# A change to a kernel

A Trainium2 kernel in raw Bass. Each change is traced through the code before it is run; then its result is given, and at the end why.

## The inputs

The reference program's inputs, by name, type and shape:

~~~text
L0_attn_x: float32 [8, 256, 256]
L0_attn_Wq: float32 [256, 2048]
L0_attn_Wk: float32 [256, 512]
L0_attn_Wv: float32 [256, 512]
L0_attn_Wo: float32 [2048, 256]
L0_attn_gq: float32 [128]
L0_attn_gk: float32 [128]
L0_ffn_gate_w: float32 [8, 256]
L0_ffn_w1: float32 [8, 176, 256]
L0_ffn_w2: float32 [8, 256, 176]
L0_ffn_w3: float32 [8, 176, 256]
L0_ffn_sw1: float32 [176, 256]
L0_ffn_sw2: float32 [256, 176]
L0_ffn_sw3: float32 [176, 256]
L0_ffn_expert_bias: float32 [8]
L0_c: float32 [8, 256]
L0_wmod: float32 [256, 1536]
L1_attn_w_q: float32 [128, 256]
L1_attn_w_k: float32 [128, 256]
L1_attn_w_v: float32 [128, 256]
L1_attn_w_o: float32 [256, 128]
L1_attn_gate: float32 [1]
L1_attn_M: float32 [128, 128]
L1_attn_z: float32 [128]
L1_ffn_norm_w: float32 [256]
L1_ffn_gate_w: float32 [16, 256]
L1_ffn_gate_b: float32 [16]
L1_ffn_w1: float32 [16, 512, 256]
L1_ffn_b1: float32 [16, 512]
L1_ffn_w2: float32 [16, 256, 256]
L1_ffn_b2: float32 [16, 256]
L1_c: float32 [8, 256]
L1_wmod: float32 [256, 1536]
~~~

## The kernel

This version passes the check below. Parts that the changes do not touch are left out, as marked.

~~~python
import numpy as np
import concourse.bass as bass
from concourse import mybir
from contextlib import ExitStack
ALU = mybir.AluOpType
ACT = mybir.ActivationFunctionType
AXX = mybir.AxisListType.X
F32 = mybir.dt.float32
BF16 = mybir.dt.bfloat16
U32 = mybir.dt.uint32
I32 = mybir.dt.int32
# ... lines 12 to 18 stand in the diff
    stage: name
    for name, stages in {
        "kv_on_pe": "k_mm v_mm k_t", "kv_on_dve": "k_var k_n k_out", "kv_on_act": "k_sq v_out",
        "rsqrt_on_pool": "ln_rs k_rs q_rs f_rs", "norm_on_dve": "ln_var ln_x",
        "mod_on_pe": "mod_mm modc_mm", "mod_on_dve": "silu mod_out mod_clamp mod_one modc_out",
        "route_on_pe": "f_t f_gate f_rank s_mm s_t", "route_on_act": "f_sq f_src f_ht f_hb f_gb f_sig f_exp s_tanh s_at",
# ... lines 25 to 31 stand in the diff
        "lin_on_pe": "qk_mm vv_mm ls_mm num o1_t wo1", "lin_on_dve": "el_min el_out ls_mask den o1", "lin_on_act": "el_exp vv_out o1_out",
        "res_on_dve": "res",
    }.items()
    for stage in stages.split()
}
ENGINE = {
    stage: (engine, float(weight))
    for engine, stages in {
        "PE": "n_mm .25 n_pre .2 n_sel .95 x_t .25 h_mm 1.8 y_mm .95 g_t .25 g_mm .95 h_t .45 k_mm 1.72 v_mm 1.72 k_t .45 mod_mm 1.72 modc_mm 3.6 f_t .45 f_gate .9 f_rank .4 s_mm 1.2 s_t .22 d_mm .3 d_t .5 d_y 2.7 "
              "p_t .33 scores .78 q_mm 1.73 q_ss .9 pv .65 wo .87 qk_mm 1.73 vv_mm .87 ls_mm .65 num .56 o1_t .22 wo1 .87",
        "ACT": "w_in 1.95 x_out .38 e_tanh .43 g_out .4 h_mod 1.05 k_sq 1.6 v_out .6 f_ht .62 f_hb .62 f_sig .2 f_sq .9 f_src .9 f_gb .6 f_exp .7 s_tanh .3 s_at .38 d_tanh .32 d_at .95 "
# ... lines 43 to 54 stand in the diff
        self.eng, self.passed = eng, {}
    def wait_ge(self, sem, value):
        if self.passed.get(sem.name, 0) < value:
            self.passed[sem.name] = value
            self.eng.wait_ge(sem, value)
class Chain:
    def __init__(self, sem):
        self.sem, self.n = sem, 0
    def up(self):
        self.n += 1
        return 1
class Plan:
# ... lines 67 to 69 left out
        self.free, self.held = list(POOLED), {}
        self.end.update({("in", load): t for load, t in LANDED.items()})
    def add(self, stage, *key, slot=0, by=1, bank=None, first=False, last=False):
        k = (stage, *key)
        sem = SIGNAL.get(stage, stage), slot
        n = self.count[sem] = self.count.get(sem, 0) + by
# ... lines 76 to 83 left out
    def chain(self, late, steps):
        self.chains.append([late, steps, next(steps), 0.0])
    def begin(self, c):
        late, steps, ask, ready = c
# ... lines 88 to 107 left out
    def run(self, until=None):
        while self.chains and (until is None or until not in self.end):
            best = None
            for c in self.chains:
                t, bank = self.begin(c)
                late = c[2].get("late", c[0])
# ... lines 114 to 138 left out
                self.chains.remove(c)
def do(stage, *key, **how):
    return {"do": (stage, *key), **how}
def lay_out():
    p = Plan()
    KV, LATE, EARLY, UNIT, FILL = 0.0, 0.0, 0.1, 0.1, 1.0
    def norm(k, b, *after):
        yield do("ln_var", k, b, after=after)
        yield do("ln_rs", k, b)
    def to_h(l, b, *after):
        yield from norm(2 * l, b, *after)
        yield do("ln_x", 2 * l, b, after=[("h_t", l, b - 1)] * (b > 0) + [("res", 1, b - 1)] * (l == 1 and b > 0))
# ... lines 151 to 176 left out
    def start_h():
        yield from to_h(0, 0, ("in", "x0"))
        for t in range(2):
            p.chain(KV, keys(0, t))
# ... lines 181 to 194 stand in the diff
            yield do("mod_out", l, n, bank=bk, last=True, after=[("mod_store", 0)] * l)
        for i in range(2):
            yield do("mod_clamp", l, i)
        yield do("mod_one", l)
        yield do("mod_store", l, slot=l, by=16)
# ... lines 200 to 208 stand in the diff
            yield from mod_rows(1)
    def queries():
# ... lines 211 to 237 left out
    def ffn0(b):
        prev = b > 0
# ... lines 240 to 258 left out
    def shared(b, i):
        bk = yield do("s_mm", b, i, first=True, after=[("f_ht", 0, b), ("in", "sw")] + [("s_x", b - 1, i)] * (b > 0))
        yield do("s_tanh", b, i, bank=bk)
        yield do("s_act", b, i, bank=bk, last=True)
        bk = yield do("s_t", b, i, first=True)
        yield do("s_at", b, i, bank=bk, last=True)
# ... lines 265 to 272 stand in the diff
        for e in range(r, 8, 2):
            room = [("d_t", b, 0, e // 4)] if i else [("d_t", b - 1, 1, e // 4)] * (b > 0)
# ... lines 275 to 281 left out
    def lin_attn(b):
# ... lines 283 to 300 left out
        f0 = yield do("wo1", b, first=True, after=[("bc", 1, b)])
        yield do("res", 1, b, bank=f0, last=True)
        p.chain(LATE, ffn1(b))
# ... lines 304 to 310 stand in the diff
        yield do("f_var", b)
        yield do("f_rs", b)
        yield do("f_src", b, after=[("f_send", 1, b - 1, 1, 3), ("f_t", 1, b - 1), ("g_t", b - 1)] * prev)
        yield do("f_gb", b, aside=True)
# ... lines 315 to 323 left out
        if b in (PART - 1, NB - 1):
            p.chain(LATE, spread(b // (NB - 1)))
        yield do("f_w", 1, b)
        p.chain(LATE, offsets(b))
# ... lines 328 to 334 stand in the diff
        bk = yield do("g_mm", b, first=True)
        yield do("g_add", b, bank=bk, last=True)
        yield do("f_gain", b, after=[("f_send", 1, b, 1, 3)] * (b == NB - 1))
        if b + 2 < NB:
            yield do("bc", 1, b + 2, slot=4 + b % 2, by=16, aside=True, after=[("f_gb", b)])
        yield do("f_x", b)
        yield do("store", b, by=16)
# ... lines 342 to 356 stand in the diff
        after = [("n_bi", 0), ("res", 0, NB - 1), ("store", PART - 1), ("f_send", 1, PART - 1, 1, 3)] + [("y_out", n - RINGS[0])] * (n >= RINGS[0])
        yield do("xb", n, slot=n % RINGS[0], by=16, after=after)
        if n + 1 < FIRST:
            p.chain(FILL, block(n + 1))
        yield do("x_t", n, bank=1, first=True, late=0.0, after=[("x_out", n - 1)] * (n > 0))
# ... lines 362 to 368 left out
        yield do("y_mm", n, bank=4 + n % 2, first=True, after=[("w2x", n)] + [("y_mm", n - 1)] * (n > 0))
        yield do("y_out", n, bank=4 + n % 2, last=True, after=[("y_add", n - 3)] * (n >= 3))
        yield do("y_add", n, slot=n % 2, by=16, after=[("y_add", n - 2)] * (n >= 2))
    def clamp(n):
        yield do("e_b", n, bank=2 + n % 2, last=True, after=[("e_a", n)] + [("y_mm", n - 3)] * (n >= 3))
    def weights_in():
        for n in range(FIRST):
            yield do("w_in", n, aside=True, after=[("w12",), ("n_bi", 0)] + [("h_mm", n - 2)] * (n >= 2))
    def weights_out():
        for n in range(FIRST):
            yield do("w2x", n, slot=n % 4, by=16, aside=True, after=[("n_bi", 0), ("res", 0, NB - 1)] + [("y_mm", n - 4)] * (n >= 4))
    def load_block(n):
        p.add("xb", n, slot=RINGS[0] + (n - FIRST) % RINGS[1], by=16)
    p.chain(KV, start_h())
    p.chain(KV, start())
    p.chain(LATE, fill())
# ... lines 385 to 423 left out
def build(nc, I, out):
    with ExitStack() as ctx:
# ... lines 426 to 433 left out
        own = {e: ctx.enter_context(nc.semaphore(f"{e}_own")) for e in ("dve", "act")}
        def done(stage, *key):
            slot, n = plan.value[(stage, *key)]
            return sems[slot], n
        def mine(stage, *key):
            return sems[plan.value[(stage, *key)][0]]
        bank = [ctx.enter_context(nc.psum_tensor(f"bank{i}", [128, 512], F32)) for i in range(8)]
# ... lines 441 to 447 stand in the diff
        BC = sb("BC", [128, 6, 1024])
        SC = sb("SC", [128, 10392])
# ... lines 450 to 458 left out
        def sc(a, n):
            return SC[:, a:a + n]
# ... lines 461 to 477 left out
        xnA = pair(RB[:, 4480:4992])
        resA = pair(RB[:, 4992:5504])
# ... lines 480 to 486 stand in the diff
        XB = (X[:, 0:12, :].rearrange("p t n -> p (t n)")[:, 0:530 * RINGS[0]].rearrange("p (r n) -> p r n", r=RINGS[0]),
              RC[:, 0:530 * RINGS[1]].rearrange("p (r n) -> p r n", r=RINGS[1]))
        F0, LA, F1 = 0, 5108, 7798
        hhT2 = tuple(sc(a, 512).rearrange("p (t c n) -> p t c n", t=2, c=2) for a in (F0, F1))
        xn2 = tuple(pair(sc(a + 512, 512)) for a in (F0, F1))
# ... lines 492 to 499 left out
        nw_ = free[:, 0:400], sc(F1, 400)
        h1, s1T, xnL = pair(sc(LA, 512)), pair(sc(LA + 1024, 512)), pair(sc(LA + 2178, 512))
        e1 = sc(LA + 512, 512)
# ... lines 503 to 509 stand in the diff
        mask1 = sb("mask1", [128, 384], BF16)
        onesf = sb("onesf", [128, 1])
# ... lines 512 to 551 left out
        zi = sb("zi", [1, 16], I32)
        bi = sb("bi", [1, 2, 2, 80], I32)
        def route(l):
            E, K = EXPERTS[l], TOPK[l]
            w = rt[:, l, :]
            v = {"w": w, "lg": pair(w[:, 8:8 + 2 * E]), "v8": pair(w[:, 40:56]), "ixf": pair(w[:, 56:72]), "gk": pair(w[:, 96:104]),
                 "dst": pair(w[:, 104:104 + 2 * K]), "pr": pair(w[:, 112:112 + 2 * E]), "sc": pair(w[:, 72:88]),
                 "oh": w[:, 144:144 + 2 * K * E].rearrange("p (t k e) -> p t k e", t=2, k=K),
                 "tmp": w[:, 272:272 + 2 * K * E].rearrange("p (t k e) -> p t k e", t=2, k=K), "Mj": Mj,
                 "xn": xn2[l], "hh": hh2[l], "hhT": hhT2[l]}
# ... lines 562 to 568 stand in the diff
        def table(i, n):
            part = n >= FIRST
            return bi[0:1, part, i, n - FIRST * part:n - FIRST * part + 1]
        def psum(stage, *key):
            return bank[plan.at[(stage, *key)]]
# ... lines 574 to 577 left out
        def modulate(eng, on, l, b):
            v = route(l)
            on.wait_ge(*done("ln_x", 2 * l + 1, b))
            on.wait_ge(*done("bc", l, b))
            if b:
                on.wait_ge(*(done("f_t", 0, b - 1) if l == 0 else done("f_x", b - 1)))
            eng.tensor_tensor(v["hh"], v["xn"], row(l, b, 512), ALU.mult).then_inc(mine("f_mul", l, b), 1)
        def shift(eng, on, l, b):
            v = route(l)
            on.wait_ge(*done("f_mul", l, b))
            eng.tensor_tensor(v["hh"], v["hh"], row(l, b, 256), ALU.add).then_inc(mine("f_add", l, b), 1)
# ... lines 589 to 596 left out
        def _(sp):
            on = Once(sp)
            sp.dma_start(cT[:, :, :, :].rearrange("p l c n -> p (l c n)"), I["cT"]).then_inc(L["cT"], 16)
            sp.dma_start(wmod[0][:, :, 0:512], wm[0][:, :, 0:512]).then_inc(L["wmA"], 16)
            sp.dma_start(Wk, I["L0_attn_Wk"].rearrange("(c p) n -> p c n", c=2)).then_inc(L["wk"], 16)
            sp.dma_start(Wv, I["L0_attn_Wv"].rearrange("(c p) n -> p c n", c=2)).then_inc(L["wv"], 16)
            sp.dma_start(Wq, I["L0_attn_Wq"].rearrange("(c p) n -> p c n", c=2)).then_inc(L["wq"], 16)
            sp.dma_start(X[:, 2:4, :], x_v[:, 2:4, :]).then_inc(L["x1"], 16)
            sp.dma_start(Wo, I["L0_attn_Wo"].rearrange("(h p) n -> p h n", p=128)).then_inc(L["wo"], 16)
            on.wait_ge(L["wq"], 16)
            for i in (2, 3, 4):
                lo, hi = x_part[i]
                sp.dma_start(X[:, lo:hi, :], x_v[:, lo:hi, :]).then_inc(L[f"x{i}"], 16)
            sp.dma_start(wmod[0][:, :, 512:1536], wm[0][:, :, 512:1536]).then_inc(L["wmB"], 16)
            sp.dma_start(wmod[1], wm[1]).then_inc(L["wm1"], 16)
            sp.dma_start(wqkv, I["wqkv"].rearrange("(c p) n -> p c n", c=2)).then_inc(L["small1"], 16)
            sp.dma_start(wo1, I["wo1"]).then_inc(L["small1"], 16)
            sp.dma_start(sw13[:, :, :], I["sw13"].rearrange("(c p) n -> p c n", c=2)).then_inc(L["sw"], 16)
            sp.dma_start(sw2[:, :, :], I["sw2"].rearrange("(c p) n -> p c n", c=2)).then_inc(L["sw"], 16)
            sp.dma_start(gw0[:, :, :].rearrange("p c n -> p (c n)"), I["gw0"]).then_inc(L["sw"], 16)
            sp.dma_start(gw1[:, :, :].rearrange("p c n -> p (c n)"), I["gw1"]).then_inc(L["small1"], 16)
            sp.dma_start(gb1[:, :], I["L1_ffn_gate_b"].rearrange("(a n) -> a n", a=1).broadcast_to([128, 16])).then_inc(L["small1"], 16)
            sp.dma_start(nw[:, :], I["nw"]).then_inc(L["small1"], 16)
            sp.dma_start(b1[:, :, :].rearrange("p j e -> p (j e)"), I["b1"]).then_inc(L["bias"], 16)
            sp.dma_start(b2[:, :], I["L1_ffn_b2"]).then_inc(L["bias"], 16)
            sp.dma_start(Mz[:, 0:128], I["L1_attn_M"]).then_inc(L["small1"], 16)
            sp.dma_start(Mz[:, 128:129], I["L1_attn_z"].rearrange("(p a) -> p a", a=1)).then_inc(L["small1"], 16)
            sp.dma_start(gat[:, 0:1], I["L1_attn_gate"].rearrange("(a n) -> a n", a=1).broadcast_to([128, 1])).then_inc(L["small1"], 16)
            def mod_store(l):
                on.wait_ge(*done("mod_one", l))
                sp.dma_start(modD[l], mrow[:, :]).then_inc(mine("mod_store", l), 16)
            def bc(l, b):
# ... lines 629 to 656 stand in the diff
                    for sent in sent_first():
                        on.wait_ge(*sent)
                    on.wait_ge(*done("store", PART - 1))
                    on.wait_ge(*done("res", 0, NB - 1))
                    on.wait_ge(*done("wo", NU - 1))
                    if n >= RINGS[0]:
# ... lines 663 to 669 stand in the diff
                    if n >= FIRST + RINGS[1]:
                        on.wait_ge(*done("y_out", n - RINGS[1]))
                r = sp.value_load(table(1, n), min_val=0, max_val=16 * REG)
                sp.dma_start(rows(n)[:, 0:ROW], xsD[bass.ds(r, 128), :]).then_inc(mine("xb", n), 16)
            def w2x(n):
                on.wait_ge(*done("n_bi", n >= FIRST))
                on.wait_ge(*done("res", 0, NB - 1))
                on.wait_ge(*done("wo", NU - 1))
# ... lines 678 to 680 left out
                sp.dma_start(W2[:, n % 4, :, :].rearrange("p c n -> p (c n)"), I["w2b"][bass.ds(r, 1), :, :].rearrange("a p n -> p (a n)")).then_inc(mine("w2x", n), 16)
            def w12():
                on.wait_ge(*done("wo", NU - 1))
                on.wait_ge(*done("res", 0, NB - 1))
                for q in range(4):
                    sp.dma_start(W1[:, 4 * q:4 * q + 4, :, :].rearrange("p e c n -> p (e c n)"), I["w1"][:, 4096 * q:4096 * q + 4096]).then_inc(mine("w12"), 16)
            def store(b):
# ... lines 688 to 694 stand in the diff
            on.wait_ge(*done("store", NB - 1))
            on.wait_ge(*done("merge"))
        @block.tensor
        def _(pe):
            on = Once(pe)
            def clear(*stage):
                held = plan.turn[stage]
                if held is not None:
                    on.wait_ge(*done(*held))
            def h_t(l, b):
                ps, x = psum("h_t", l, b), (xnA, xnL)[l]
                on.wait_ge(*done("ln_x", 2 * l, b))
# ... lines 707 to 744 left out
            def modc_mm(l):
# ... lines 746 to 751 left out
                m.then_inc(mine("modc_mm", l), 1)
            def f_t(l, b):
                v = route(l)
                on.wait_ge(*done("f_add" if l == 0 else "f_src", *((l, b) if l == 0 else (b,))))
# ... lines 756 to 834 left out
            def scores(u):
# ... lines 836 to 845 left out
                pe.matmul(diagonal, identb, triadd.unsqueeze(1).broadcast_to([128, 2, 128]), start=False, stop=True, skip_group_check=True).then_inc(mine("scores", u), 1)
# ... lines 847 to 855 left out
            def q_ss(p):
                on.wait_ge(*done("q_sq", p))
# ... lines 858 to 870 left out
            def wo(u):
# ... lines 872 to 900 left out
            def h_mm(n):
# ... lines 902 to 985 left out
        def _(act):
# ... lines 987 to 989 left out
            def silu_t(l):
# ... lines 991 to 994 left out
            def tables():
# ... lines 996 to 1053 left out
            def gate_t():
                on.wait_ge(L["small1"], 128)
                act.activation(gat[:, 1:2], gat[:, 0:1], ACT.Tanh, scale=0.5).then_inc(mine("gate_t"), 1)
            def f_sq(b):
# ... lines 1058 to 1072 left out
            def f_gb(b):
                on.wait_ge(*done("bc", 1, b))
                if b:
                    on.wait_ge(*done("f_send", 1, b - 1, 1, 3))
                act.activation(route(1)["src"][:, :, 273:529], row(1, b, 768), ACT.Copy, scale=0.5).then_inc(mine("f_gb", b), 1)
# ... lines 1078 to 1109 left out
            def f_sig(b):
                v = route(0)
                on.wait_ge(*done("f_gate", 0, b))
                act.activation(v["sc"], pair(psum("f_sig", b)[:, 0:16]), ACT.Tanh, scale=0.5).then_inc(mine("f_sig", b), 1)
# ... lines 1114 to 1125 left out
            def w_in(n):
                on.wait_ge(*done("n_bi", n >= FIRST))
                on.wait_ge(*done("w12"))
                on.wait_ge(L["small1"], 128)
                if n >= 2:
                    on.wait_ge(*done("h_mm", n - 2))
# ... lines 1132 to 1134 left out
                m.then_inc(mine("w_in", n), 1)
            def x_out(n):
                on.wait_ge(*done("x_t", n))
                if n >= 2:
                    on.wait_ge(*done("h_mm", n - 2))
# ... lines 1140 to 1153 left out
            def vv_out(b):
                on.wait_ge(*done("vv_mm", b))
                on.wait_ge(*done("ones_v"))
# ... lines 1157 to 1172 left out
        def _(dve):
            on, ch, ex = Once(dve), Chain(own["dve"]), {}
# ... lines 1175 to 1177 left out
            def silu(l):
                on.wait_ge(*done("silu_t", l))
# ... lines 1180 to 1182 left out
            def modc_out(l):
                on.wait_ge(*done("modc_mm", l))
                dve.tensor_copy(modT[:, l, 0:2, :], pair(psum("modc_out", l)[:, 0:16])).then_inc(ch.sem, ch.up())
                dve.tensor_scalar(modT[:, l, 2:4, :], pair(psum("modc_out", l)[:, 16:32]), 1.0, None, ALU.add).then_inc(mine("modc_out", l), 1)
            def mod_out(l, n):
                on.wait_ge(*done("mod_mm", l, n))
                if l == 1:
                    on.wait_ge(*done("mod_store", 0))
# ... lines 1191 to 1204 left out
            def ln_var(k, b):
# ... lines 1206 to 1208 left out
                elif k == 1:
                    on.wait_ge(*done("res", 0, b))
                elif k == 2:
                    on.wait_ge(*done("s_x", b, 1))
                else:
                    on.wait_ge(*done("res", 1, b))
# ... lines 1215 to 1221 left out
            def ln_x(k, b):
                j = 2 * b
                on.wait_ge(*done("ln_rs", k, b))
# ... lines 1225 to 1228 left out
                elif k == 2:
                    dst = xnL
                    on.wait_ge(*done("bc", 1, 0))
                    if b:
                        on.wait_ge(*done("h_t", 1, b - 1))
                        on.wait_ge(*done("res", 1, b - 1))
                else:
                    dst = xn2[k // 2]
                    if k == 3 and b == 0:
                        on.wait_ge(*done("zrow_store"))
                        on.wait_ge(*done("acc_zero"))
                        on.wait_ge(*done("bc", 1, 0))
                    if b:
                        on.wait_ge(*(done("f_mul", 0, b - 1) if k == 1 else done("f_sq", b - 1)))
                for t in range(2):
                    m = dve.tensor_scalar(dst[:, t, :], X[:, j + t, :], mv[:, j + t, 0:1], rs[:, j + t, 1:2], ALU.subtract, ALU.mult)
                m.then_inc(mine("ln_x", k, b), 1)
            def f_mul(l, b):
                if not (l == 0 and b < NB - 1):
                    modulate(dve, on, l, b)
            def f_add(l, b):
                if not (l == 0 and b < NB - 1):
                    shift(dve, on, l, b)
            def f_var(b):
                w = rt[:, 1, :]
                on.wait_ge(*done("f_sq", b))
                dve.tensor_scalar(w[:, 2:4], w[:, 0:2], 1.0 / 256, 1e-5, ALU.mult, ALU.add).then_inc(mine("f_var", b), 1)
            def f_top(l, b):
                v, E = route(l), EXPERTS[l]
                if l == 0:
                    on.wait_ge(*done("f_sig", b))
                    on.wait_ge(L["tables"], 112)
                    dve.tensor_scalar(v["sc"], v["sc"], 0.5, 0.5, ALU.mult, ALU.add).then_inc(ch.sem, ch.up())
                    on.wait_ge(ch.sem, ch.n)
                    dve.tensor_tensor(v["lg"], v["sc"], ebias[:, :].unsqueeze(1).broadcast_to([128, 2, E]), ALU.add).then_inc(ch.sem, ch.up())
                else:
                    on.wait_ge(*done("f_gate", l, b))
                    dve.tensor_tensor(v["lg"], pair(psum("f_top", l, b)[:, 0:2 * E]), gb1[:, :].unsqueeze(1).broadcast_to([128, 2, E]), ALU.add).then_inc(ch.sem, ch.up())
# ... lines 1267 to 1277 left out
            def f_hot(l, b):
# ... lines 1279 to 1282 left out
                on.wait_ge(L["tables"], 112)
                dve.tensor_tensor(v["oh"], iotaE[:, 0:E].unsqueeze(1).unsqueeze(1).broadcast_to([128, 2, K, E]),
                                  v["ixf"][:, :, 0:K].unsqueeze(3).broadcast_to([128, 2, K, E]), ALU.is_equal).then_inc(ch.sem, ch.up())
# ... lines 1286 to 1294 left out
            def f_gw(b):
# ... lines 1296 to 1300 left out
                dve.tensor_tensor(v["pr"], v["pr"], v["sc"], ALU.mult).then_inc(ch.sem, ch.up())
# ... lines 1302 to 1325 left out
            def f_w(l, b):
                v = route(l)
                on.wait_ge(*done("f_sum", l, b))
                dve.tensor_tensor(v["gk"], v["gk"], v["w"][:, 92:94].unsqueeze(2).broadcast_to([128, 2, 4]), ALU.mult).then_inc(ch.sem, ch.up())
# ... lines 1330 to 1333 left out
                dve.tensor_tensor(v["tmp"], v["oh"], v["gk"].unsqueeze(3).broadcast_to([128, 2, 4, 16]), ALU.mult).then_inc(ch.sem, ch.up())
                on.wait_ge(ch.sem, ch.n)
                dve.tensor_reduce(v["src"][:, :, 257:273], v["tmp"].rearrange("p t k e -> p t e k"), AXX, ALU.add).then_inc(mine("f_w", l, b), 1)
            def f_pos(l, b):
# ... lines 1338 to 1340 left out
                dve.tensor_tensor(v["pr"], pair(psum("f_pos", l, b)[:, 0:2 * E]), baseE[:, 0:E].unsqueeze(1).broadcast_to([128, 2, E]), ALU.add).then_inc(ch.sem, ch.up())
                on.wait_ge(ch.sem, ch.n)
                dve.tensor_tensor(v["tmp"], v["oh"], v["pr"].unsqueeze(2).broadcast_to([128, 2, K, E]), ALU.mult).then_inc(ch.sem, ch.up())
                on.wait_ge(ch.sem, ch.n)
                dve.tensor_reduce(v["dst"], v["tmp"], AXX, ALU.add).then_inc(ch.sem, ch.up())
                on.wait_ge(ch.sem, ch.n)
                if b:
                    on.wait_ge(*done("f_send", l, b - 1, 1, K - 1))
# ... lines 1349 to 1353 left out
                on.wait_ge(ch.sem, ch.n)
                dve.tensor_tensor(a[:, 0:176], a[:, 176:352], ps[:, 176:352], ALU.mult).then_inc(mine("s_act", b, i), 1)
# ... lines 1356 to 1362 stand in the diff
                on.wait_ge(*done("k_sq", b, t))
                dve.tensor_scalar(ss[:, t, 4:8], ss[:, t, 0:4], 1.0 / 128, 1e-6, ALU.mult, ALU.add).then_inc(mine("k_var", b, t), 1)
            def k_n(b, t):
                ps = psum("k_n", b, t)
                on.wait_ge(*done("k_rs", b, t))
# ... lines 1368 to 1372 left out
                dve.tensor_tensor(kn[:, t, :].rearrange("p (g n) -> p g n", g=4), ps[:, :].rearrange("p (g n) -> p g n", g=4),
                                  kr[:, t, 0:4].unsqueeze(2).broadcast_to([128, 4, 128]), ALU.mult).then_inc(mine("k_n", b, t), 1)
# ... lines 1375 to 1381 left out
            def b1_one():
                on.wait_ge(L["bias"], 32)
                dve.tensor_scalar(b1[:, 2:4, :], b1[:, 2:4, :], 1.0, None, ALU.add).then_inc(mine("b1_one"), 1)
# ... lines 1385 to 1389 left out
            def gate():
                on.wait_ge(*done("gate_t"))
                dve.tensor_scalar(gat[:, 2:3], gat[:, 1:2], 0.5, 0.5, ALU.mult, ALU.add).then_inc(ch.sem, ch.up())
                dve.tensor_scalar(gat[:, 3:4], gat[:, 1:2], -0.5, 0.5, ALU.mult, ALU.add).then_inc(mine("gate"), 1)
            def zrow():
                on.wait_ge(*done("zrow_0"))
                on.wait_ge(L["tables"], 112)
                dve.tensor_copy(zt[:, 256:257].bitcast(U32), tokid[:, 16:17]).then_inc(mine("zrow"), 1)
# ... lines 1398 to 1402 left out
            def q_var(p):
                on.wait_ge(*done("q_ss", p))
                if p >= 2:
                    on.wait_ge(*done("q_rs", p - 2))
                dve.tensor_scalar(qs[:, p % 2, 0:4], psum("q_var", p)[:, 0:4], 128e-6, None, ALU.add).then_inc(mine("q_var", p), 1)
            def s_max(u):
# ... lines 1409 to 1414 left out
                on.wait_ge(*done("q_rs", u // 2))
                dve.scalar_tensor_tensor(s[:, 2:4], s[:, 0:2], -1.0, rq, ALU.mult, ALU.mult).then_inc(mine("s_max", u), 1)
            def s_rec(u):
                s = sm[:, u % 4, :]
# ... lines 1419 to 1425 stand in the diff
                    on.wait_ge(*done("h_t", 1, b))
                for t in range(2):
                    j = 2 * b + t
                    dve.tensor_tensor(tmp[:, t, :], ps[:, t * 256:t * 256 + 256], g, ALU.mult).then_inc(ch.sem, ch.up())
# ... lines 1430 to 1433 left out
                m.then_inc(mine("res", l, b), 1)
            def n_blk(part):
                ps, w, E = psum("n_blk", part), nw_[part], 16
                on.wait_ge(*done("n_mm", part))
                if part:
                    on.wait_ge(*done("f_t", 1, NB - 1))
# ... lines 1440 to 1446 stand in the diff
                on.wait_ge(ch.sem, ch.n)
                dve.tensor_copy(w[0:E, 0:1], spi[0:E, 1:2]).then_inc(ch.sem, ch.up())
# ... lines 1449 to 1452 left out
                dve.tensor_copy(spb[0:E, 0:1], w[0:E, 0:1]).then_inc(mine("n_blk", part), 1)
            def n_tab(part):
# ... lines 1455 to 1465 left out
                else:
                    dve.tensor_scalar(used[0:E, 1:2], w[0:E, 1:2], -1.0, float(FIRST), ALU.mult, ALU.add).then_inc(ch.sem, ch.up())
# ... lines 1468 to 1471 left out
            def n_bi(part):
# ... lines 1473 to 1477 left out
                dve.tensor_tensor(bi[0:1, part, 1, :], ps[0:1, 0:80], w[0:1, 320:400], ALU.add).then_inc(mine("n_bi", part), 1)
            def expert(n):
                on.wait_ge(*done("n_bi", n >= FIRST))
                return dve.value_load(table(0, n), min_val=0, max_val=15)
            def e_a(n):
                if n in (0, FIRST):
                    ex[n] = expert(n)
                on.wait_ge(*done("b1_one"))
                on.wait_ge(*done("h_mm", n))
# ... lines 1487 to 1507 left out
            def y_out(n):
                on.wait_ge(*done("y_mm", n))
                on.wait_ge(*done("xb", n))
                if n >= 3:
                    on.wait_ge(*done("y_add", n - 3))
                dve.tensor_copy(to[:, n % 3:n % 3 + 1], rows(n)[:, 256:257].bitcast(U32)).then_inc(ch.sem, ch.up())
                on.wait_ge(ch.sem, ch.n)
                dve.scalar_tensor_tensor(YB[:, n % 3, :], psum("y_out", n)[:, 0:256], rows(n)[:, bass.ds(ex[n] + 257, 1)], rows(n)[:, 273:529], ALU.mult, ALU.mult).then_inc(mine("y_out", n), 1)
            def ones_v():
                dve.memset(V1[:, :, 128:129], 1.0).then_inc(mine("ones_v"), 1)
# ... lines 1518 to 1531 left out
            def den(b, t):
# ... lines 1533 to 1536 left out
                if t == 1:
# ... lines 1538 to 1542 left out
                    on.wait_ge(*done("gate"))
# ... lines 1544 to 1561 left out
        def _(pool):
# ... lines 1563 to 1568 left out
            def ln_rs(k, b):
                on.wait_ge(*done("ln_var", k, b))
                pow_half(rs[:, 2 * b:2 * b + 2, 1], rs[:, 2 * b:2 * b + 2, 0], 2, mine("ln_rs", k, b))
            def k_rs(b, t):
                on.wait_ge(*done("k_var", b, t))
                pow_half(kr[:, t, 0:4], ss[:, t, 4:8], 4, mine("k_rs", b, t))
            def q_rs(p):
# ... lines 1576 to 1579 left out
            def f_rs(b):
                on.wait_ge(*done("f_var", b))
                pow_half(rt[:, 1, 4:6], rt[:, 1, 2:4], 2, mine("f_rs", b))
            def q_sq(p):
# ... lines 1584 to 1587 left out
                pool.tensor_tensor(sq, q, q, ALU.mult).then_inc(mine("q_sq", p), 1)
            def f_mul(l, b):
                if l == 0 and b < NB - 1:
                    modulate(pool, on, l, b)
            def f_add(l, b):
                if l == 0 and b < NB - 1:
                    shift(pool, on, l, b)
            def f_gain(b):
                v = route(1)
                on.wait_ge(*done("g_add", b))
                pool.tensor_tensor(v["hh"], v["hh"], row(1, b, 768), ALU.mult).then_inc(mine("f_gain", b), 1)
            def f_x(b):
                x = X[:, 2 * b:2 * b + 2, :]
                on.wait_ge(*done("f_gain", b))
                pool.tensor_tensor(x, x, route(1)["hh"], ALU.add).then_inc(mine("f_x", b), 1)
            def f_send(l, b, i, k):
# ... lines 1604 to 1616 stand in the diff
                on.wait_ge(*done("acc_zero"))
                on.wait_ge(*done("store", (PART if n < FIRST else NB) - 1))
                if n >= 2:
                    on.wait_ge(*done("y_add", n - 2))
                pool.indirect_dma_start((out_r, accD)[n % 2], bass.IndirectOffsetOnAxis(to[:, n % 3:n % 3 + 1], 0), YB[:, n % 3, :], None,
                                        bounds_check=2047, oob_is_err=False, compute_op=ALU.add).then_inc(mine("y_add", n), 16)
            def merge():
                on.wait_ge(*done("y_add", NBLK - 2))
                on.wait_ge(*done("y_add", NBLK - 1))
                for i in range(4):
# ... lines 1627 to 1633 stand in the diff
def consts():
    k = np.arange(128)
# ... lines 1636 to 1679 left out
~~~

## The check

Each version is built for the chip and then run in the instruction-level simulator with its race detector on. The run must end, and the outputs must be finite and agree with the reference within bounds. A version can fail by a data race, a semaphore race, a deadlock, NaN or inf, wrong values, a read of memory that it has not written, or a refusal by the build. The simulator fills memory that was never written with NaN and refuses most reads of bytes that still belong to an earlier tile.

## Change 1, to the kernel above

~~~diff
--- before.py
+++ after.py
@@ -12,7 +12,7 @@
 NB, NT, NU = 8, 16, 128
 EXPERTS, TOPK = (8, 16), (2, 4)
 NBLK, REG, ROW = 79, 2048 + 128, 529
-FIRST, PART = 24, 6
+FIRST, PART = 22, 6
 RINGS = 5, 11
 POOLED = (0, 6, 7)
 SIGNAL = {
@@ -25,7 +25,7 @@
         "route_on_dve": "f_var f_top f_hot f_gw f_sum f_macc f_w f_pos s_act s_x",
         "dense_on_pe": "d_mm d_t d_y", "dense_on_act": "d_tanh d_at", "dense_on_dve": "d_act",
         "gain_on_pool": "f_gain f_x",
-        "set_on_act": "silu_t gate_t", "set_on_dve": "b1_one gate zrow ones_v", "set_on_pool": "zeros zrow_0",
+        "set_on_act": "silu_t gate_t", "set_on_dve": "b1_one gate zrow ones_v", "set_on_pool": "zeros w0_in zrow_0",
         "count_on_pe": "n_mm n_pre n_sel", "count_on_dve": "n_blk n_tab n_bi",
         "block_on_pe": "x_t h_mm y_mm", "block_on_act": "w_in x_out e_tanh", "block_on_dve": "e_a e_b e_g e_act y_out",
         "b2_on_pe": "g_t g_mm", "b2_on_dve": "g_add",
@@ -43,12 +43,12 @@
                "silu_t .3 gate_t .2 s_exp 1.15 p_tout .5 p_norm .82 o_out .4 el_exp .64 vv_out .4 o1_out .4",
         "DVE": "n_blk .9 n_tab 1.0 n_bi .5 e_a .65 e_b .7 e_g .43 e_act .43 y_out .5 g_add .75 silu .4 b1_one .1 gate .2 zrow .13 ones_v .06 mod_out .7 mod_clamp 1.5 mod_one .3 modc_out .3 ln_var 1.25 ln_x .76 f_var .2 f_top 1.05 f_hot .75 f_gw .5 f_sum .3 f_macc .2 f_w .9 f_pos .95 "
                "s_act .72 s_x .88 d_act .7 k_var .18 k_n .7 k_out .75 q_out .7 q_var .18 s_max .84 s_rec .18 res 1.7 el_min .7 el_out .7 ls_mask .56 den .65 o1 .7",
-        "POOL": "y_add 1.6 zeros .3 zrow_0 1.9 ln_rs .75 k_rs 1.05 q_rs 1.05 f_rs .75 q_sq 1.08 f_mul 1.3 f_add 1.3 f_gain 1.1 f_x 1.15 f_send 1.2",
-        "SP": "pad 1.2 w12 2.0 xb 1.2 w2x 1.2 store .1 bc .1 mod_store .1 acc_zero 2.8 zrow_store 8.0",
+        "POOL": "y_add 1.6 zeros .3 w0_in 1.6 zrow_0 .5 ln_rs .75 k_rs 1.05 q_rs 1.05 f_rs .75 q_sq 1.08 f_mul 1.3 f_add 1.3 f_gain 1.1 f_x 1.15 f_send 1.2",
+        "SP": "clear 2.0 w12 2.0 xb 1.2 w2x 1.2 store .1 bc .1 mod_store .1 acc_zero 2.8 zrow_store 2.0",
     }.items()
     for stage, weight in zip(stages.split()[::2], stages.split()[1::2])
 }
-HOP, LANDING = 0.2, {"bc": 5.0, "mod_store": 4.0, "pad": 3.0, "w12": 22.0, "xb": 3.2, "w2x": 3.5, "y_add": 4.0, "f_send": 3.0, "store": 4.0}
+HOP, LANDING = 0.2, {"bc": 5.0, "mod_store": 4.0, "clear": 14.0, "w12": 22.0, "xb": 3.2, "w2x": 3.5, "y_add": 4.0, "f_send": 3.0, "store": 4.0}
 LANDED = {"x0": 4.5, "cT": 4.0, "wmA": 6.0, "wk": 10.0, "wv": 11.5, "wq": 17.0, "wo": 24.0, "x": 30.0, "wmB": 45.0, "wm1": 50.0, "sw": 55.0, "small1": 55.0, "tables": 20.0, "w0": 60.0}
 class Once:
     def __init__(self, eng):
@@ -181,14 +181,18 @@
             p.chain(KV, values(0, t))
     def fill():
         yield do("zeros")
-        yield do("zrow_0", after=[("in", "wo")])
-        yield do("zrow", after=[("in", "tables")])
+        yield do("w0_in", after=[("in", "wo")])
         yield do("ones_v")
         yield do("acc_zero", by=16)
-        yield do("zrow_store", by=32)
         yield do("gate_t", after=[("in", "small1")])
         yield do("gate")
         yield do("b1_one")
+    def no_rows():
+        yield do("zrow_0", after=[("modc_mm", 1)])
+        yield do("zrow", after=[("in", "tables")])
+        yield do("zrow_store", by=16)
+        for j in range(REG // 128):
+            yield do("clear", j, slot=j, by=16)
     def mod_rows(l):
         for n in range(3):
             bk = yield do("mod_mm", l, n, first=True, after=[("silu", l), ("in", "wm1" if l else "wmB")])
@@ -200,9 +204,9 @@
         if l == 1:
             bk = yield do("modc_mm", 1, first=True)
             yield do("modc_out", 1, bank=bk, last=True)
-            yield do("bc", 0, 3, slot=3, by=16, aside=True)
             for b in range(2):
                 yield do("bc", 1, b, slot=4 + b, by=16, aside=True)
+            p.chain(LATE, no_rows())
         else:
             for b in range(3):
                 yield do("bc", 0, b, slot=b, by=16, aside=True)
@@ -265,8 +269,8 @@
         bk = yield do("d_y", b, i, first=True, after=[("d_at", b, i, 0), ("d_at", b, i, 1)])
         yield do("s_x", b, i, bank=bk, last=True)
         if i == 1:
-            if b + 4 < NB:
-                yield do("bc", 0, b + 4, slot=b, by=16, after=[("s_x", b, 0)], aside=True)
+            if b + 3 < NB:
+                yield do("bc", 0, b + 3, slot=b % 3, by=16, after=[("s_x", b, 0)], aside=True)
             p.chain(LATE, lin_attn(b))
     def dense(b, i, r):
         before = [("d_act", b, 0, 6 + r)] if i else [("d_act", b - 1, 1, 6 + r)] * (b > 0)
@@ -304,7 +308,7 @@
     def ffn1(b):
         prev = b > 0
         yield from norm(3, b)
-        yield do("ln_x", 3, b, after=[("zrow_store",), ("acc_zero",)] * (b == 0) + [("f_sq", b - 1)] * prev)
+        yield do("ln_x", 3, b, after=[("acc_zero",)] * (b == 0) + [("f_sq", b - 1)] * prev)
         yield do("f_mul", 1, b, after=[("f_x", b - 1)] * prev)
         yield do("f_add", 1, b)
         yield do("f_sq", b)
@@ -328,7 +332,7 @@
         yield do("f_pos", 1, b, bank=bk, last=True, after=[("f_rank", 1, b)])
         for i in range(2):
             for k in range(4):
-                yield do("f_send", 1, b, i, k, slot=b % 4, by=16, aside=True, after=[("f_gb", b)])
+                yield do("f_send", 1, b, i, k, slot=b % 4, by=16, aside=True, after=[("f_gb", b), ("clear", 2 * b + 1)])
     def offsets(b):
         bk = yield do("g_t", b, first=True)
         yield do("g_out", b, bank=bk, last=True, after=[("g_mm", b - 1)] * (b > 0))
@@ -342,15 +346,10 @@
     def spread(part):
         bk = yield do("n_mm", part, first=True, after=[("s_x", PART - 1, 1)] + [("f_t", 1, NB - 1), ("f_gate", 1, NB - 1)] * part)
         yield do("n_blk", part, bank=bk)
-        if part:
-            p.chain(LATE, fill_up())
         yield do("n_pre", part, bank=bk)
         yield do("n_tab", part, bank=bk)
         yield do("n_sel", part, bank=bk)
         yield do("n_bi", part, bank=bk, last=True)
-    def fill_up():
-        for ex in range(16):
-            yield do("pad", ex, by=16, aside=True)
     def last_weights():
         yield do("w12", by=64, after=[("wo", NU - 1), ("res", 0, NB - 1)])
     def block(n):
@@ -441,7 +440,6 @@
         modD = [nc.dram_tensor(f"modD{l}", (8, 1536), F32, kind="Internal").ap() for l in range(2)]
         xsD = nc.dram_tensor("xsD", (128 + 16 * REG, ROW), F32, kind="Internal").ap()
         accD = nc.dram_tensor("accD", (2048, 256), F32, kind="Internal").ap()
-        zD = nc.dram_tensor("zD", (128, ROW), F32, kind="Internal").ap()
         RA = sb("RA", [128, 16384])
         RB = sb("RB", [128, 12608])
         X = sb("X", [128, NT, 256])
@@ -480,7 +478,8 @@
         WS = RB[:, 0:2048].rearrange("p (r c n) -> p r c n", r=2, c=2)
         W2 = RB[:, 2048:4096].rearrange("p (r c n) -> p r c n", r=4, c=2)
         XT, AA = (RB[:, 4096 + 512 * i:4608 + 512 * i].rearrange("p (r n) -> p r n", r=2) for i in range(2))
-        free = BC[:, 0:2, :].rearrange("p b n -> p (b n)")
+        free = BC[:, 2:4, :].rearrange("p b n -> p (b n)")
+        zt = BC[:, 3, 0:ROW]
         AC = free[:, 0:512].rearrange("p (r n) -> p r n", r=2)
         AB, YB = (free[:, 512 + 768 * i:1280 + 768 * i].rearrange("p (r n) -> p r n", r=3) for i in range(2))
         wmod = [BC[:, 3 * l:3 * l + 3, :].rearrange("p b n -> p (b n)").rearrange("p (c n) -> p c n", c=2) for l in range(2)]
@@ -503,7 +502,7 @@
         V1, A1 = pair(sc(LA + 1536, 258)), sc(LA + 1794, 384)
         o1b, O1T = pair(e1[:, 0:256]), e1[:, 256:512]
         mrow, mtmp = SC[0:8, LA:LA + 1536], SC[0:8, F1 + 1024:F1 + 1536]
-        zz, zt = sc(F1, 256), sc(F1 + 256, 529)
+        zz = sc(F1, 256)
         ident = sb("ident", [128, 128])
         cb16 = sb("cb16", [128, 128 * 4], BF16)
         identb, triadd, ustrict, ones_b = (cb16[:, 128 * i:128 * i + 128] for i in range(4))
@@ -562,7 +561,7 @@
             v["src"] = v["hh"] if l == 0 else xsc.rearrange("p (t n) -> p t n", t=2)
             return v
         def row(l, b, a):
-            return BC[:, (b % 4, 4 + b % 2)[l], a:a + 256].unsqueeze(1).broadcast_to([128, 2, 256])
+            return BC[:, (b % 3, 4 + b % 2)[l], a:a + 256].unsqueeze(1).broadcast_to([128, 2, 256])
         def rows(n):
             part = n >= FIRST
             return XB[part][:, (n - FIRST * part) % RINGS[part], :]
@@ -629,28 +628,26 @@
                 on.wait_ge(*done("mod_store", l))
                 if l == 0 and b < 3:
                     on.wait_ge(*done("mod_mm", 0, 2))
-                elif l == 0 and b >= 4:
-                    on.wait_ge(*done("s_x", b - 4, 1))
-                    on.wait_ge(*done("f_add", 0, b - 4))
+                elif l == 0 and b >= 3:
+                    on.wait_ge(*done("s_x", b - 3, 1))
+                    on.wait_ge(*done("f_add", 0, b - 3))
                 elif l == 1 and b >= 2:
                     on.wait_ge(*done("f_gain", b - 2))
                     on.wait_ge(*done("f_gb", b - 2))
                     on.wait_ge(*done("f_add", 1, b - 2))
                 else:
                     on.wait_ge(*done("modc_mm", 1))
-                sp.dma_start(BC[:, (b % 4, 4 + b % 2)[l], :], modD[l][b:b + 1, 512:1536].broadcast_to([128, 1024])).then_inc(mine("bc", l, b), 16)
+                sp.dma_start(BC[:, (b % 3, 4 + b % 2)[l], :], modD[l][b:b + 1, 512:1536].broadcast_to([128, 1024])).then_inc(mine("bc", l, b), 16)
             def acc_zero():
                 on.wait_ge(*done("zeros"))
                 sp.dma_start(accD.rearrange("(a p) n -> p a n", p=128), zz.unsqueeze(1).broadcast_to([128, 16, 256])).then_inc(mine("acc_zero"), 16)
             def zrow_store():
                 on.wait_ge(*done("zrow"))
-                sp.dma_start(zD, zt).then_inc(mine("zrow_store"), 16)
                 sp.dma_start(xsD[0:128, :], zt).then_inc(mine("zrow_store"), 16)
-            def pad(ex):
-                on.wait_ge(*done("n_blk", 1))
-                on.wait_ge(*done("zrow_store"))
-                r = sp.value_load(zi[0:1, ex:ex + 1], min_val=128, max_val=128 + 16 * REG - 128)
-                sp.dma_start(xsD[bass.ds(r, 128), :], zD).then_inc(mine("pad", ex), 16)
+            def clear(j):
+                on.wait_ge(*done("zrow"))
+                to_rows = xsD[128:128 + 16 * REG, :].rearrange("(e a p) n -> a p e n", e=16, p=128)
+                sp.dma_start(to_rows[j], zt.unsqueeze(1).broadcast_to([128, 16, ROW])).then_inc(mine("clear", j), 16)
             def xb(n):
                 if n < FIRST:
                     on.wait_ge(*done("n_bi", 0))
@@ -663,7 +660,8 @@
                         on.wait_ge(*done("y_out", n - RINGS[0]))
                 else:
                     on.wait_ge(*done("n_bi", 1))
-                    on.wait_ge(*done("pad", 15))
+                    on.wait_ge(*done("clear", REG // 128 - 1))
+                    on.wait_ge(*done("zrow_store"))
                     for sent in all_sent():
                         on.wait_ge(*sent)
                     on.wait_ge(*done("wo1", NB - 1))
@@ -688,7 +686,7 @@
                 on.wait_ge(*done("f_x", b))
                 sp.dma_start(out_v[:, b, :, :], X[:, 2 * b:2 * b + 2, :]).then_inc(mine("store", b), 16)
             run = {"mod_store": mod_store, "bc": bc, "acc_zero": acc_zero, "zrow_store": zrow_store,
-                   "pad": pad, "xb": xb, "w12": w12, "w2x": w2x, "store": store}
+                   "clear": clear, "xb": xb, "w12": w12, "w2x": w2x, "store": store}
             for stage, *key in plan.order:
                 if stage in run:
                     run[stage](*key)
@@ -1356,7 +1354,7 @@
             def s_x(b, i):
                 a, j = sact[:, i, 0:256], 2 * b + i
                 on.wait_ge(*done("d_y", b, i))
-                dve.tensor_tensor(a, psum("s_x", b, i)[:, 0:256], BC[:, b % 4, 768:1024], ALU.mult).then_inc(ch.sem, ch.up())
+                dve.tensor_tensor(a, psum("s_x", b, i)[:, 0:256], BC[:, b % 3, 768:1024], ALU.mult).then_inc(ch.sem, ch.up())
                 on.wait_ge(ch.sem, ch.n)
                 dve.tensor_tensor(X[:, j, :], X[:, j, :], a, ALU.add).then_inc(mine("s_x", b, i), 1)
             def k_var(b, t):
@@ -1419,7 +1417,7 @@
                 on.wait_ge(*done("s_exp", u))
                 dve.reciprocal(s[:, 6:8], s[:, 4:6]).then_inc(mine("s_rec", u), 1)
             def res(l, b):
-                ps, tmp, g = psum("res", l, b), (resA, xnL)[l], BC[:, (b % 4, 4 + b % 2)[l], 0:256]
+                ps, tmp, g = psum("res", l, b), (resA, xnL)[l], BC[:, (b % 3, 4 + b % 2)[l], 0:256]
                 on.wait_ge(*(done("wo", 16 * b + 15) if l == 0 else done("wo1", b)))
                 on.wait_ge(*done("bc", l, b))
                 if l == 1:
@@ -1440,7 +1438,7 @@
                     on.wait_ge(*done("f_gate", 1, NB - 1))
                     dve.tensor_tensor(zi[0:1, 0:E], ps[0:1, 16:16 + E], baseE[0:1, 0:E], ALU.add).then_inc(ch.sem, ch.up())
                 else:
-                    on.wait_ge(*done("f_add", 0, 4))
+                    on.wait_ge(*done("f_add", 0, PART - 1))
                 dve.tensor_scalar(spi[0:E, 0:1], ps[0:E, 0:1], 127.0 * part, None, ALU.add).then_inc(ch.sem, ch.up())
                 on.wait_ge(ch.sem, ch.n)
                 dve.tensor_scalar(spi[0:E, 1:2], spi[0:E, 0:1], 7, None, ALU.logical_shift_right).then_inc(ch.sem, ch.up())
@@ -1604,13 +1602,17 @@
                 on.wait_ge(*done("f_pos", 1, b))
                 on.wait_ge(*done("f_w", 1, b))
                 on.wait_ge(*done("f_gb", b))
+                on.wait_ge(*done("clear", 2 * b))
+                on.wait_ge(*done("clear", 2 * b + 1))
                 pool.indirect_dma_start(xsD[:, :], bass.IndirectOffsetOnAxis(pu[:, i, k:k + 1], 0), route(1)["src"][:, i, 0:ROW], None).then_inc(mine("f_send", l, b, i, k), 16)
             def zeros():
                 pool.memset(zz, 0.0).then_inc(mine("zeros"), 1)
-            def zrow_0():
+            def w0_in():
                 on.wait_ge(L["wo"], 16)
                 pool.dma_start(w13[:, :, :, :].rearrange("p c e n -> p c (e n)"), I["w13"].rearrange("(c p) n -> p c n", c=2)).then_inc(L["w0"], 16)
                 pool.dma_start(w2[:, :, :, :].rearrange("p c e n -> p c (e n)"), I["w2"].rearrange("(c p) n -> p c n", c=2)).then_inc(L["w0"], 16)
+            def zrow_0():
+                on.wait_ge(*done("modc_mm", 1))
                 pool.memset(zt, 0.0).then_inc(mine("zrow_0"), 1)
             def y_add(n):
                 on.wait_ge(*done("y_out", n))
@@ -1627,7 +1629,7 @@
                     pool.dma_start(out_r[512 * i:512 * i + 512, :].rearrange("(a c) n -> a (c n)", c=8), accD[512 * i:512 * i + 512, :].rearrange("(a c) n -> a (c n)", c=8),
                                    accum_op=ALU.add, max_dma_last_dim=8192).then_inc(mine("merge"), 16)
             run = {"ln_rs": ln_rs, "k_rs": k_rs, "q_rs": q_rs, "f_rs": f_rs, "q_sq": q_sq, "f_mul": f_mul, "f_add": f_add, "f_gain": f_gain, "f_x": f_x,
-                   "f_send": f_send, "zeros": zeros, "zrow_0": zrow_0, "y_add": y_add, "merge": merge}
+                   "f_send": f_send, "zeros": zeros, "w0_in": w0_in, "zrow_0": zrow_0, "y_add": y_add, "merge": merge}
             for stage, *key in plan.order:
                 if stage in run:
                     run[stage](*key)
~~~

### Trace

1. The hunks in order, without judgement.
   - `FIRST` goes from 24 to 22. It sets the number of first-part blocks and the split used by `rows` and `table`.
   - `SIGNAL`: `set_on_pool` now serves `zeros w0_in zrow_0`.
   - Weights: `w0_in` and `clear` are added and `pad` is dropped.
   - `fill()`: `zrow_0`, `zrow` and `zrow_store` leave, and `w0_in` enters. A new chain `no_rows()` holds `zrow_0`, `zrow`, `zrow_store` and `clear` 0 to 16, each clear with its own slot.
   - `mod_rows(1)` starts `no_rows()` and drops `bc(0, 3)`. `shared`/`s_x` now requests `bc(0, b + 3)` in slot `b % 3`.
   - `ffn1`: the plan edge to `zrow_store` is dropped. `f_send` gains an edge to `clear(2b+1)`. `fill_up` is removed.
   - Memory: `zD` is gone. `free` moves to `BC[:, 2:4]` and `zt` to `BC[:, 3, 0:529]`. `row`, `s_x` and `res` use `b % 3`.
   - SP: waits in `bc`, `zrow_store`, `clear` in place of `pad`, and waits in `xb`.
   - DVE: `n_blk(0)` waits for `f_add(0, 5)`.
   - Pool: `f_send` waits on two clears, and the old `zrow_0` is split into `w0_in` and `zrow_0`.

2. `FIRST = 22`. First-part blocks are n = 0..21 and second-part blocks are n = 22..78, which is 57 blocks. `bi` has 80 columns per part, so indices 0..21 and 0..56 fit. XB ring slots for n = 22, 23 and 33 are 0, 1 and 0 of 11, and the reuse wait begins at n = 33 with `y_out(22)`. This closes.

3. BC slots for layer 0. The b sequence 0..7 gives slots 0,1,2,0,1,2,0,1. For b = 3, `bc` waits for `s_x(0, 1)` and `f_add(0, 0)`, and the plan requests it from b = 0 with slot 0. For b = 7 it waits for `s_x(4, 1)` and `f_add(0, 4)`, slot 1. Another reader, `res(0, b)`, feeds the same X rows that `s_x(b, 1)` later updates, through `ln_var` for k == 1, which waits for `res(0, b)`. The semaphore slot is `b % 3` in both places, since the key b + 3 is given `slot=b % 3`. This closes.

4. Does anything in slot 2 outlive `free`? Slot 2 holds b = 2 and b = 5, and b = 8 does not exist. `nw_[0]` is `free[:, 0:400]`, inside slot 2. `n_blk(0)` waits for `n_mm(0)` and `f_add(0, 5)`. The last DVE read of slot 2 is `s_x(5, 1)`, which the plan places before `n_mm(0)`. The old constant 4 matched old slot 0, and the new `PART - 1` = 5 matches slot 2. This closes.

5. Is `zt` free when it is first written? `zt` lies in `BC[:, 3]`, which is part of `wmod[1] = BC[:, 3:6]`. `pool.memset(zt, 0.0)` now follows `on.wait_ge(*done("modc_mm", 1))`. The `bc(1, b)` copies in slots 4 and 5 follow the same event. No layer 0 row uses slot 3 any more. The closing line is that `modc_mm` wait.

6. Clears against sends. REG = 2176 gives 17 clears, each covering 128 rows of every expert. A send of batch b can reach rank 256(b+1) − 1, the last row of clear 2b+1. For b = 0 the waits are clears 0 and 1, and for b = 7 they are clears 14 and 15. Clear 16 is waited for by `xb` from n = 22. Each clear has its own semaphore and reaches 16. The destination step `(e a p) n -> a p e n` is on the DRAM side, and the SBUF source keeps its partitions in dim 0. This closes for coverage.

7. Is `zt` still read when the expert buffers overwrite it? `zt` equals `free` columns 1024..1552. `AB[2]` is 1024..1279 and `YB[0]` is 1280..1535. `y_out(0)` on DVE writes `YB[0]` after `y_mm(0)` and `xb(0)`. `xb(0)` waits for `sent_first()`, whose sends run to batch 5 and so cover clears 0..11. No printed wait orders clear 16's read before `y_out(0)`, and left-out lines are unchanged, so they cannot name the new stage `clear`. The Trainium skill's page "DMA: Bandwidth & Descriptors" says that within one queue of one engine an earlier descriptor has finished reading when a later one completes. That could cover the case if `clear(16)` is issued before `xb(0)`. Whether the detector credits this is not shown. The question stays open as a possible race.

8. Semaphore arithmetic for the split stage. The plan's `add` takes `sem = SIGNAL.get(stage, stage), slot` and `n = self.count[sem] = self.count.get(sem, 0) + by`, with `by=1` by default. Three stages share `set_on_pool`, slot 0. In chain order:
   - `yield do("zeros")`: count 1.
   - `yield do("w0_in", after=[("in", "wo")])`: count 2.
   - `yield do("zrow_0", after=[("modc_mm", 1)])`: count 3.

9. The increments really issued on `set_on_pool`:
   - `pool.memset(zz, 0.0).then_inc(mine("zeros"), 1)` brings it to 1.
   - `w0_in()` waits for `L["wo"]`, then issues two DMAs, both with `.then_inc(L["w0"], 16)`. The body ends there, and no `mine("w0_in")` appears.
   - `pool.memset(zt, 0.0).then_inc(mine("zrow_0"), 1)` brings it to 2.

   In the old code one stage, `zrow_0`, issued both DMAs and the memset, so one increment matched one count. The split added a count without an increment.

10. Could `zrow_0` be planned before `w0_in`, so that its value is 2? `w0_in` is the second step of `fill`, behind the landing of `wo` at 24.0. `zrow_0` needs `modc_mm(1)`, which follows the `mod_mm(1, n)` steps behind `wm1`, at 50.0. Both chains are LATE. The order zeros, w0_in, zrow_0 is what these times give, although the planner's selection lines are left out. In the reverse order `zrow_0` would be satisfied, since `w0_in`'s own value is waited for by no printed line.

11. Who waits? DVE's `zrow()` begins `on.wait_ge(*done("zrow_0"))`, that is `set_on_pool >= 3`. The semaphore stops at 2. DVE runs its stages in plan order, so it stays there. On SP, `zrow_store` and `clear` wait for `zrow`, and `f_send` on Pool waits for the clears. Every later DVE stage, such as `ln_x(3, 0)`, is behind the blocked wait too. `acc_zero` waits for `zeros` = 1 and is unaffected.

12. Remaining places. The wait for `zrow_store` in `ln_x(3, 0)` is kept in code, and its count is now 16, with one store and `by=16`. `pad` is gone from the plan, the SP table and the `xb` wait together. `zi` is still written by `n_blk(1)` but no longer read by a pad, which is harmless.

13. Weighing. The missing increment of `w0_in` leaves DVE at `zrow` on the order that the planned times give, before any clear is issued and long before `y_out(0)`. The possible race of step 7 therefore lies behind it and is not reached. The forecast is a hang on `set_on_pool >= 3`.

Verdict before the run: it deadlocks (chance of passing: 3 in 100).

### Result

The version deadlocked.

~~~text
DeadlockException: Deadlock detected!
simulate(): machine quiescent with 37 timeline(s) still parked — deadlock:
  Core 0: DVE is stuck at I-13282 (EventSemaphore, just before kernel.py:1395): set_on_pool_0 (Sem100) is 2 and must be >= 3. Everything found on this core that 
~~~

## Trying a fix

Steps 8, 9 and 11 found this fault: `zrow()` on DVE wants `set_on_pool_0` >= 3 and it holds 2. `w0_in` is counted but signals only `L["w0"]`. A repair must make its count 0; every other new stage issues what it counts.

~~~diff
--- before.py
+++ after.py
@@ -182,5 +182,5 @@
     def fill():
         yield do("zeros")
-        yield do("w0_in", after=[("in", "wo")])
+        yield do("w0_in", by=0, after=[("in", "wo")])
         yield do("ones_v")
         yield do("acc_zero", by=16)
~~~

With `by=0`, `zeros` counts 1 and `zrow_0` counts 2, which are the two increments Pool issues, so `zrow` passes. No printed line waits for `w0_in`. The left-out planner lines likely pass `by` through unchanged. The main remaining risk is step 7: the reads of `zt` by `clear(16)` against writes to `AB` and `YB`. `xb(0)` follows on the SP queue, and its writes come after those reads if both use the same rings, so a pass is more likely. Chance of passing: 77 in 100.

The patched version passed the check.

The pass confirms that the surplus count of `w0_in` was the fault; the patched version was not run on a chip. The patch cures it and gives up nothing: the two DMAs still signal `L["w0"]`. A count of 0 was not the only repair, although the try says that a repair must make it 0: taking `w0_in` out of the `set_on_pool` list in `SIGNAL` would remove the same surplus from the shared semaphore, and an increment of `mine("w0_in")` really issued by Pool would match the count. The forecast guessed at the left-out planner lines for `by`. The run does not show which order keeps `zt` safe in step 7.

## Why change 1 failed

The rule comes from the kernel's own counting code: `add` hands out the sum of the counts on that semaphore up to and including the stage, so the stage's own increment reaches that value only if the increments really issued up to it add up to those counts. Before the change one stage, `zrow_0`, issued both weight DMAs and the memset, with one count and one increment. A chip would be harmed too: the code issues no third increment, so DVE would wait for ever there, which the Trainium skill's page on debugging hangs calls an unsatisfiable semaphore wait.

The trace in hindsight. The forecast was right. Steps 8, 9 and 11 decided it, and they hold.

Step 10 inferred the order of `w0_in` and `zrow_0` from landing times, because the planner's selection lines are left out. The required value in the message settles that order.

Step 7 left open whether clear 16 may still read `zt` when `y_out(0)` writes `YB[0]`. The failing run says nothing on it, since it stopped before any clear. The patched version keeps the same layout and the same `clear` waits, and the detector accepted it. Within one ring a later packet's write comes after an earlier packet's read, so `xb(0)` could supply the order if it follows clear 16 on the same rings. No printed line shows that it does, and the version was not run on a chip.

To carry over. When a stage of a counted plan is split in two, match every planned count on the shared semaphore with an increment really issued on it. A new stage that signals only elsewhere must add nothing to a count on which a later wait rests.
